# Per-block pooled sums on VectorE, and a re-spaced schedule for the front and last MLP work in the final step

A Trainium2 kernel in raw Bass, reviewed for correctness before it was run.

## The reference

~~~python
import numpy as np
import jax
import jax.numpy as jnp
def _softmax(x, axis=-1):
    return jax.nn.softmax(x, axis=axis)
def _gelu(x):
    return jax.nn.gelu(x, approximate=True)
def _silu(x):
    return jax.nn.silu(x)
def _sigmoid(x):
    return jax.nn.sigmoid(x)
def _layernorm(x, axis=-1, eps=1e-05):
    m = jnp.mean(x, axis=axis, keepdims=True)
    v = jnp.var(x, axis=axis, keepdims=True)
    return (x - m) / jnp.sqrt(v + eps)
def _scatter_add(tgt, idx, src, axis=0):
    return tgt.at[idx].add(src)
def _segment_sum(src, seg, n):
    return jax.ops.segment_sum(src, seg, n)
kernel_name = 'mk_dlrm_tower_d1_rec_r8_3a6445'
def setup_inputs(seed: int=0):
    np.random.seed(seed)
    _w = jnp.asarray
    def _rec_inputs():
        import jax
        import jax.numpy as jnp
        _tk = jax.random.key(seed)
        dense_ctx = jax.random.normal(jax.random.fold_in(_tk, 190), (512, 16), jnp.float32)
        ids = jnp.stack([jax.random.randint(jax.random.fold_in(_tk, 200 + f), (512,), 0, v, jnp.int32) for f, v in enumerate([1250, 1250, 12500, 1250, 125000, 1250, 1250, 12500, 125000, 1250, 125000, 1000, 1000, 125000, 1000, 125000, 1250, 1250, 1250, 125000, 1250, 1250, 12500, 12500, 12500, 12500, 125000, 125000, 1000, 1000, 1250, 125000, 125000, 12500, 1250, 125000, 1000, 12500, 1250])], axis=1)
        tbl_0 = 0.05 * jax.random.normal(jax.random.fold_in(_tk, 500 + 0), (1250, 16), jnp.float32)
        tbl_1 = 0.05 * jax.random.normal(jax.random.fold_in(_tk, 500 + 1), (1250, 16), jnp.float32)
        tbl_2 = 0.05 * jax.random.normal(jax.random.fold_in(_tk, 500 + 2), (12500, 16), jnp.float32)
        tbl_3 = 0.05 * jax.random.normal(jax.random.fold_in(_tk, 500 + 3), (1250, 16), jnp.float32)
        tbl_4 = 0.05 * jax.random.normal(jax.random.fold_in(_tk, 500 + 4), (125000, 16), jnp.float32)
        tbl_5 = 0.05 * jax.random.normal(jax.random.fold_in(_tk, 500 + 5), (1250, 16), jnp.float32)
        tbl_6 = 0.05 * jax.random.normal(jax.random.fold_in(_tk, 500 + 6), (1250, 16), jnp.float32)
        tbl_7 = 0.05 * jax.random.normal(jax.random.fold_in(_tk, 500 + 7), (12500, 16), jnp.float32)
        tbl_8 = 0.05 * jax.random.normal(jax.random.fold_in(_tk, 500 + 8), (125000, 16), jnp.float32)
        tbl_9 = 0.05 * jax.random.normal(jax.random.fold_in(_tk, 500 + 9), (1250, 16), jnp.float32)
        tbl_10 = 0.05 * jax.random.normal(jax.random.fold_in(_tk, 500 + 10), (125000, 16), jnp.float32)
        tbl_11 = 0.05 * jax.random.normal(jax.random.fold_in(_tk, 500 + 11), (1000, 16), jnp.float32)
        tbl_12 = 0.05 * jax.random.normal(jax.random.fold_in(_tk, 500 + 12), (1000, 16), jnp.float32)
        tbl_13 = 0.05 * jax.random.normal(jax.random.fold_in(_tk, 500 + 13), (125000, 16), jnp.float32)
        tbl_14 = 0.05 * jax.random.normal(jax.random.fold_in(_tk, 500 + 14), (1000, 16), jnp.float32)
        tbl_15 = 0.05 * jax.random.normal(jax.random.fold_in(_tk, 500 + 15), (125000, 16), jnp.float32)
        tbl_16 = 0.05 * jax.random.normal(jax.random.fold_in(_tk, 500 + 16), (1250, 16), jnp.float32)
        tbl_17 = 0.05 * jax.random.normal(jax.random.fold_in(_tk, 500 + 17), (1250, 16), jnp.float32)
        tbl_18 = 0.05 * jax.random.normal(jax.random.fold_in(_tk, 500 + 18), (1250, 16), jnp.float32)
        tbl_19 = 0.05 * jax.random.normal(jax.random.fold_in(_tk, 500 + 19), (125000, 16), jnp.float32)
        tbl_20 = 0.05 * jax.random.normal(jax.random.fold_in(_tk, 500 + 20), (1250, 16), jnp.float32)
        tbl_21 = 0.05 * jax.random.normal(jax.random.fold_in(_tk, 500 + 21), (1250, 16), jnp.float32)
        tbl_22 = 0.05 * jax.random.normal(jax.random.fold_in(_tk, 500 + 22), (12500, 16), jnp.float32)
        tbl_23 = 0.05 * jax.random.normal(jax.random.fold_in(_tk, 500 + 23), (12500, 16), jnp.float32)
        tbl_24 = 0.05 * jax.random.normal(jax.random.fold_in(_tk, 500 + 24), (12500, 16), jnp.float32)
        tbl_25 = 0.05 * jax.random.normal(jax.random.fold_in(_tk, 500 + 25), (12500, 16), jnp.float32)
        tbl_26 = 0.05 * jax.random.normal(jax.random.fold_in(_tk, 500 + 26), (125000, 16), jnp.float32)
        tbl_27 = 0.05 * jax.random.normal(jax.random.fold_in(_tk, 500 + 27), (125000, 16), jnp.float32)
        tbl_28 = 0.05 * jax.random.normal(jax.random.fold_in(_tk, 500 + 28), (1000, 16), jnp.float32)
        tbl_29 = 0.05 * jax.random.normal(jax.random.fold_in(_tk, 500 + 29), (1000, 16), jnp.float32)
        tbl_30 = 0.05 * jax.random.normal(jax.random.fold_in(_tk, 500 + 30), (1250, 16), jnp.float32)
        tbl_31 = 0.05 * jax.random.normal(jax.random.fold_in(_tk, 500 + 31), (125000, 16), jnp.float32)
        tbl_32 = 0.05 * jax.random.normal(jax.random.fold_in(_tk, 500 + 32), (125000, 16), jnp.float32)
        tbl_33 = 0.05 * jax.random.normal(jax.random.fold_in(_tk, 500 + 33), (12500, 16), jnp.float32)
        tbl_34 = 0.05 * jax.random.normal(jax.random.fold_in(_tk, 500 + 34), (1250, 16), jnp.float32)
        tbl_35 = 0.05 * jax.random.normal(jax.random.fold_in(_tk, 500 + 35), (125000, 16), jnp.float32)
        tbl_36 = 0.05 * jax.random.normal(jax.random.fold_in(_tk, 500 + 36), (1000, 16), jnp.float32)
        tbl_37 = 0.05 * jax.random.normal(jax.random.fold_in(_tk, 500 + 37), (12500, 16), jnp.float32)
        tbl_38 = 0.05 * jax.random.normal(jax.random.fold_in(_tk, 500 + 38), (1250, 16), jnp.float32)
        _rk = jax.random.fold_in(_tk, 7)
        W_top1 = 0.0606339 * jax.random.normal(jax.random.fold_in(_tk, 801), (272, 512), jnp.float32)
        W_top2 = 0.0441942 * jax.random.normal(jax.random.fold_in(_tk, 802), (512, 256), jnp.float32)
        W_top3 = 0.0625 * jax.random.normal(jax.random.fold_in(_tk, 803), (256, 1), jnp.float32)
        b_top1 = jnp.zeros((512,), jnp.float32)
        b_top2 = jnp.zeros((256,), jnp.float32)
        return (dense_ctx, ids, tbl_0, tbl_1, tbl_2, tbl_3, tbl_4, tbl_5, tbl_6, tbl_7, tbl_8, tbl_9, tbl_10, tbl_11, tbl_12, tbl_13, tbl_14, tbl_15, tbl_16, tbl_17, tbl_18, tbl_19, tbl_20, tbl_21, tbl_22, tbl_23, tbl_24, tbl_25, tbl_26, tbl_27, tbl_28, tbl_29, tbl_30, tbl_31, tbl_32, tbl_33, tbl_34, tbl_35, tbl_36, tbl_37, tbl_38, W_top1, b_top1, W_top2, b_top2, W_top3)
    dense_ctx, ids, tbl_0, tbl_1, tbl_2, tbl_3, tbl_4, tbl_5, tbl_6, tbl_7, tbl_8, tbl_9, tbl_10, tbl_11, tbl_12, tbl_13, tbl_14, tbl_15, tbl_16, tbl_17, tbl_18, tbl_19, tbl_20, tbl_21, tbl_22, tbl_23, tbl_24, tbl_25, tbl_26, tbl_27, tbl_28, tbl_29, tbl_30, tbl_31, tbl_32, tbl_33, tbl_34, tbl_35, tbl_36, tbl_37, tbl_38, W_top1, b_top1, W_top2, b_top2, W_top3 = _rec_inputs()
    def _L0_rec_setup():
        import jax, jax.numpy as jnp
        import numpy as np
        B, M, D = (1024, 39, 16)
        S1, S2 = (128, 128)
        def _cin_layer(x0, xk, W, b):
            out = jnp.einsum('bhd,bmd,shm->bsd', xk, x0, W) + b[None, :, None]
            return jax.nn.relu(out)
        key = jax.random.key(seed)
        k0, k1, k2 = jax.random.split(key, 3)
        x0 = jax.random.normal(k0, (B, M, D), dtype=jnp.float32)
        W1 = jax.random.normal(k1, (S1, M, M), dtype=jnp.float32) * 0.05
        b1 = jnp.zeros((S1,), dtype=jnp.float32)
        W2 = jax.random.normal(k2, (S2, S1, M), dtype=jnp.float32) * 0.05
        b2 = jnp.zeros((S2,), dtype=jnp.float32)
        return {'x0': x0, 'W1': W1, 'b1': b1, 'W2': W2, 'b2': b2}
    _L0_rec_all = _L0_rec_setup()
    _L0_rec_in = {k: v for k, v in _L0_rec_all.items() if k in ('W1', 'b1', 'W2', 'b2')}
    del _L0_rec_all
    return {'dense_ctx': dense_ctx, 'ids': ids, 'tbl_0': tbl_0, 'tbl_1': tbl_1, 'tbl_2': tbl_2, 'tbl_3': tbl_3, 'tbl_4': tbl_4, 'tbl_5': tbl_5, 'tbl_6': tbl_6, 'tbl_7': tbl_7, 'tbl_8': tbl_8, 'tbl_9': tbl_9, 'tbl_10': tbl_10, 'tbl_11': tbl_11, 'tbl_12': tbl_12, 'tbl_13': tbl_13, 'tbl_14': tbl_14, 'tbl_15': tbl_15, 'tbl_16': tbl_16, 'tbl_17': tbl_17, 'tbl_18': tbl_18, 'tbl_19': tbl_19, 'tbl_20': tbl_20, 'tbl_21': tbl_21, 'tbl_22': tbl_22, 'tbl_23': tbl_23, 'tbl_24': tbl_24, 'tbl_25': tbl_25, 'tbl_26': tbl_26, 'tbl_27': tbl_27, 'tbl_28': tbl_28, 'tbl_29': tbl_29, 'tbl_30': tbl_30, 'tbl_31': tbl_31, 'tbl_32': tbl_32, 'tbl_33': tbl_33, 'tbl_34': tbl_34, 'tbl_35': tbl_35, 'tbl_36': tbl_36, 'tbl_37': tbl_37, 'tbl_38': tbl_38, 'W_top1': W_top1, 'b_top1': b_top1, 'W_top2': W_top2, 'b_top2': b_top2, 'W_top3': W_top3, 'L0_rec_W1': _L0_rec_in['W1'], 'L0_rec_b1': _L0_rec_in['b1'], 'L0_rec_W2': _L0_rec_in['W2'], 'L0_rec_b2': _L0_rec_in['b2']}
def reference(dense_ctx, ids, tbl_0, tbl_1, tbl_2, tbl_3, tbl_4, tbl_5, tbl_6, tbl_7, tbl_8, tbl_9, tbl_10, tbl_11, tbl_12, tbl_13, tbl_14, tbl_15, tbl_16, tbl_17, tbl_18, tbl_19, tbl_20, tbl_21, tbl_22, tbl_23, tbl_24, tbl_25, tbl_26, tbl_27, tbl_28, tbl_29, tbl_30, tbl_31, tbl_32, tbl_33, tbl_34, tbl_35, tbl_36, tbl_37, tbl_38, W_top1, b_top1, W_top2, b_top2, W_top3, L0_rec_W1, L0_rec_b1, L0_rec_W2, L0_rec_b2):
    import jax
    import jax.numpy as jnp
    def _L0_rec_ref(x0, W1, b1, W2, b2):
        import jax, jax.numpy as jnp
        import numpy as np
        B, M, D = (1024, 39, 16)
        S1, S2 = (128, 128)
        def _cin_layer(x0, xk, W, b):
            out = jnp.einsum('bhd,bmd,shm->bsd', xk, x0, W) + b[None, :, None]
            return jax.nn.relu(out)
        x1 = _cin_layer(x0, x0, W1, b1)
        x2 = _cin_layer(x0, x1, W2, b2)
        p1 = x1.sum(axis=-1)
        p2 = x2.sum(axis=-1)
        return jnp.concatenate([p1, p2], axis=-1)
    e = jnp.stack([tbl_0[ids[:, 0]], tbl_1[ids[:, 1]], tbl_2[ids[:, 2]], tbl_3[ids[:, 3]], tbl_4[ids[:, 4]], tbl_5[ids[:, 5]], tbl_6[ids[:, 6]], tbl_7[ids[:, 7]], tbl_8[ids[:, 8]], tbl_9[ids[:, 9]], tbl_10[ids[:, 10]], tbl_11[ids[:, 11]], tbl_12[ids[:, 12]], tbl_13[ids[:, 13]], tbl_14[ids[:, 14]], tbl_15[ids[:, 15]], tbl_16[ids[:, 16]], tbl_17[ids[:, 17]], tbl_18[ids[:, 18]], tbl_19[ids[:, 19]], tbl_20[ids[:, 20]], tbl_21[ids[:, 21]], tbl_22[ids[:, 22]], tbl_23[ids[:, 23]], tbl_24[ids[:, 24]], tbl_25[ids[:, 25]], tbl_26[ids[:, 26]], tbl_27[ids[:, 27]], tbl_28[ids[:, 28]], tbl_29[ids[:, 29]], tbl_30[ids[:, 30]], tbl_31[ids[:, 31]], tbl_32[ids[:, 32]], tbl_33[ids[:, 33]], tbl_34[ids[:, 34]], tbl_35[ids[:, 35]], tbl_36[ids[:, 36]], tbl_37[ids[:, 37]], tbl_38[ids[:, 38]]], axis=1)
    z = _L0_rec_ref(e, L0_rec_W1, L0_rec_b1, L0_rec_W2, L0_rec_b2)
    z = z.reshape(z.shape[0], -1)
    h = jnp.concatenate([z, dense_ctx], axis=1)
    h = jnp.maximum(h @ W_top1 + b_top1, 0.0)
    h = jnp.maximum(h @ W_top2 + b_top2, 0.0)
    y = h @ W_top3
    return y
_drawn_inputs = setup_inputs
def setup_inputs(seed=0):
    import zlib
    import numpy as np
    out = dict(_drawn_inputs(seed))
    spreads = {'b_top1': (0.0, 0.1),
     'b_top2': (0.0, 0.1),
     'L0_rec_b1': (0.0, 0.1),
     'L0_rec_b2': (0.0, 0.1)}
    factors = {'tbl_0': 4.375,
     'tbl_1': 4.583,
     'tbl_2': 7.741,
     'tbl_3': 6.395,
     'tbl_4': 6.939,
     'tbl_5': 7.185,
     'tbl_6': 6.181,
     'tbl_7': 4.755,
     'tbl_8': 8.0,
     'tbl_9': 8.0,
     'tbl_10': 6.577,
     'tbl_11': 6.109,
     'tbl_12': 5.287,
     'tbl_14': 8.0,
     'tbl_15': 6.438,
     'tbl_16': 7.571,
     'tbl_17': 4.786,
     'tbl_18': 5.919,
     'tbl_19': 4.647,
     'tbl_20': 8.0,
     'tbl_21': 3.396,
     'tbl_22': 8.0,
     'tbl_23': 7.61,
     'tbl_24': 7.928,
     'tbl_25': 5.193,
     'tbl_26': 4.68,
     'tbl_27': 6.379,
     'tbl_28': 8.0,
     'tbl_29': 5.429,
     'tbl_30': 5.328,
     'tbl_31': 3.244,
     'tbl_32': 8.0,
     'tbl_33': 7.509,
     'tbl_34': 7.621,
     'tbl_35': 7.676,
     'tbl_36': 8.0,
     'tbl_37': 8.0,
     'tbl_38': 6.373,
     'tbl_13': 4.156}
    for name, (base, spread) in spreads.items():
        noise = np.random.default_rng([zlib.crc32(name.encode()), seed]).standard_normal(out[name].shape)
        drawn = base * np.exp(spread * noise) if base else spread * noise
        out[name] = jnp.asarray(drawn.astype(out[name].dtype))
    for name, factor in factors.items():
        out[name] = (out[name] * factor).astype(out[name].dtype)
    return out
~~~

## The kernel before

This version passed the check below.

~~~python
import concourse.bass as bass
from concourse import mybir
from contextlib import ExitStack
TABLES = 39
def build_tower(nc, dense_t, ids, tables, w1_fwd, w1_rev, b1, w2_t, b2, w_top1, b_top1, w_top2,
                b_top2, w_top3, y_out):
    F32, F32R, I32 = mybir.dt.float32, mybir.dt.float32r, mybir.dt.int32
    ALU = mybir.AluOpType
    ACT = mybir.ActivationFunctionType
    AX = mybir.AxisListType.X
    P = 128
    BATCH, FIELDS = ids.shape
    D = tables[0].shape[1]
    S = b1.shape[0]
    BLOCKS = BATCH // P
    TILES = 4
    STEPS_PER_BLOCK = D // TILES
    STEPS = BLOCKS * STEPS_PER_BLOCK
    LEAD = 2
    SHIFTS = (FIELDS + 1) // 2
    PAIRS = FIELDS * SHIFTS
    KS = P // FIELDS
    KR = KS * FIELDS
    KT = -(-SHIFTS // KS)
    k_rows = [min(KR, PAIRS - KR * t) for t in range(KT)]
    WIDE = FIELDS + SHIFTS - 1
    STEP_X0 = FIELDS * TILES
    NS = TILES * P
    PAIR = 2
    GM = 4
    KINDS = "AVAVAAVAAV"
    NG = len(KINDS)
    groups = [(g, min(GM, FIELDS - GM * g)) for g in range(NG)]
    V_GROUPS = [x for x in groups if KINDS[x[0]] == "V"]
    A_GROUPS = [x for x in groups if KINDS[x[0]] == "A"]
    NV, NA = len(V_GROUPS), len(A_GROUPS)
    V_OPS = sum(n for _, n in V_GROUPS)
    ADDS = NA - 2
    V_RING, A_RING = 2, 4
    assert (TILES * NV) % V_RING == 0 and (TILES * NA) % A_RING == 0
    assert KINDS[-1] == "V" and GM * NG >= FIELDS and all(n == GM for _, n in A_GROUPS)
    T_AT = 20
    STAGE_AT = T_AT - 3
    X0T_AT = T_AT + 2
    L1_AT = [11, 14, 18, 21, 25, 28, 32]
    PAIRS_AT = [at - 4 for at in L1_AT]
    RELU_AT = L1_AT[-1] + 1
    LO_AT = RELU_AT + 2
    P1_AT = 3
    FAR0_BY = "VAVVAAA"
    FINISH_AT = [(2, 1), (2, 2), (2, 3), (3, 0), (3, 1)]
    MLP_AT = [6, 9, 12, 15, 18, 22, 26, 30]
    RELUS_AT = [at + 2 for at in MLP_AT]
    LAST_MLP_AT = 34
    P1_SUM_AT, P2_SUM_AT = 5, 2
    HID1, HID2 = w_top1.shape[1], w_top2.shape[1]
    C1, C2 = HID1 // P, HID2 // P
    DENSE = dense_t.shape[0]
    assert len(MLP_AT) == 1 + C1 + C2 + 1 and C1 == A_RING and C2 == 2
    LAST = slice((BLOCKS - 1) * P, BLOCKS * P)
    FRONT = slice(0, (BLOCKS - 1) * P)
    NF = (BLOCKS - 1) * P
    ctx = ExitStack()
    with ctx:
        def sb(name, shape, dt=F32):
            return ctx.enter_context(nc.sbuf_tensor(name, shape, dt))
        def pb(name, shape):
            return ctx.enter_context(nc.psum_tensor(name, shape, F32))
        def sem(name):
            return ctx.enter_context(nc.semaphore(name))
        ids_sb = sb("ids_sb", [P, BLOCKS * FIELDS], I32)
        ids_blk = sb("ids_blk", [P, FIELDS], I32)
        rows = sb("rows", [P, WIDE * D])
        x0 = sb("x0", [P, STEPS * STEP_X0])
        factors0 = sb("factors0", [P, KT + 1, TILES * KR])
        x0_step = sb("x0_step", [P, STEP_X0])
        x0_t = sb("x0_t", [PAIR * FIELDS, TILES // PAIR, P])
        scratch = nc.dram_tensor("x0_scratch", (WIDE, NS), F32, kind="Internal").ap()
        near = sb("near", [KR, NS])
        far = sb("far", [KR, KT, NS])
        pairs = sb("pairs", [KR, KT, NS])
        ident = sb("ident", [P, P])
        ones = sb("ones", [P, P])
        w1f = sb("w1f", [KR, KT, S])
        w1r = sb("w1r", [KR, KT, S])
        w1s = sb("w1s", [KR, KT, S])
        w2 = sb("w2", [S, FIELDS * S])
        w2_hi = sb("w2_hi", [S, FIELDS * S], F32R)
        w2_lo = sb("w2_lo", [S, FIELDS * S], F32R)
        b1c = sb("b1c", [S, 1])
        b2r = sb("b2r", [P, S])
        x1 = sb("x1", [S, NS])
        x1_hi = sb("x1_hi", [S, NS], F32R)
        x1_lo = sb("x1_lo", [S, NS], F32R)
        prod = sb("prod", [P, NA, GM * S])
        psum_g = sb("psum_g", [P, 2, GM * S])
        acc = sb("acc", [P, 2, 2 * S])
        fold = sb("fold", [P, GM * S])
        total = sb("total", [P, S])
        p1 = sb("p1", [S, STEPS * P])
        p2 = sb("p2", [P, STEPS * S])
        p1_t = sb("p1_t", [S, BATCH])
        p2_n = sb("p2_n", [P, BLOCKS - 1, S])
        p2_t = sb("p2_t", [S, BATCH])
        dense = sb("dense", [DENSE, BATCH])
        wt1 = sb("wt1", [P, 2, HID1])
        wt1_dense = sb("wt1_dense", [DENSE, HID1])
        wt2 = sb("wt2", [P, C1, HID2])
        wt3 = sb("wt3", [P, C2])
        bt1 = sb("bt1", [P, C1])
        bt2 = sb("bt2", [P, C2])
        hid1 = sb("hid1", [P, C1, BATCH])
        hid2 = sb("hid2", [P, C2, BATCH])
        y_sb = sb("y_sb", [1, BATCH])
        yv = [pb(f"yv{i}", [P, GM * S]) for i in range(V_RING)]
        ya = [pb(f"ya{i}", [P, GM * S]) for i in range(A_RING)]
        x0_ps = pb("x0_ps", [P, NS])
        x1_ps = pb("x1_ps", [P, NS])
        far0_banks = yv + ya
        ids_in = sem("ids_in")
        w1_in = sem("w1_in")
        w2_in = sem("w2_in")
        bias_in = sem("bias_in")
        mlp_in = sem("mlp_in")
        ones_set = sem("ones_set")
        ident_set = sem("ident_set")
        ids_staged = sem("ids_staged")
        rows_in = sem("rows_in")
        x0_ready = sem("x0_ready")
        w1_fold = sem("w1_fold")
        w2_hi_set = sem("w2_hi_set")
        w2_lo_set = sem("w2_lo_set")
        wrap_set = sem("wrap_set")
        near0_laid = sem("near0_laid")
        far0_laid_a = sem("far0_laid_a")
        far0_laid_v = sem("far0_laid_v")
        near0_full = sem("near0_full")
        near0_set = sem("near0_set")
        far0_full = sem("far0_full")
        x0_staged = sem("x0_staged")
        x0t_full = sem("x0t_full")
        x0t_set = sem("x0t_set")
        scratch_in = sem("scratch_in")
        factors_in = sem("factors_in")
        pairs_done = sem("pairs_done")
        l1_done = sem("l1_done")
        x1_done = sem("x1_done")
        hi_done = sem("hi_done")
        lo_done = sem("lo_done")
        p1_done = sem("p1_done")
        ya_full = sem("ya_full")
        yv_full = sem("yv_full")
        prod_done = sem("prod_done")
        added = sem("added")
        macs = sem("macs")
        fold_a = sem("fold_a")
        fold_b = sem("fold_b")
        fold_c = sem("fold_c")
        fold_d = sem("fold_d")
        p2_done = sem("p2_done")
        p1_summed = sem("p1_summed")
        p2_summed = sem("p2_summed")
        p2t_full = sem("p2t_full")
        p2t_set = sem("p2t_set")
        h1_full = sem("h1_full")
        h1_set = sem("h1_set")
        h1_last_a = sem("h1_last_a")
        h1_last_v = sem("h1_last_v")
        h2_full = sem("h2_full")
        h2_set = sem("h2_set")
        h2_last_a = sem("h2_last_a")
        h2_last_v = sem("h2_last_v")
        y_full = sem("y_full")
        y_set = sem("y_set")
        y_stored = sem("y_stored")
        def factor0_rows(shift, n):
            return bass.AP(rows, (shift or 0) * D, [[WIDE * D, P], [1, TILES], [0 if shift is None else D, n],
                                                    [D, FIELDS]])
        def factor0_slot(slot, n):
            return factors0[:, slot, :].rearrange("p (q j m) -> p q j m", q=TILES, j=KS)[:, :, 0:n, :]
        def x0_scalar(i, q, m):
            return x0[:, bass.ds(i * STEP_X0 + (m * TILES + q), 1)]
        def w2_cols(w, g, n):
            return w[:, GM * g * S:(GM * g + n) * S]
        block = ctx.enter_context(nc.Block())
        @block.sync
        def _(sp):
            sp.dma_start(ids_sb[:].rearrange("p (k f) -> p k f", f=FIELDS),
                         ids.rearrange("(k p) f -> p k f", p=P)).then_inc(ids_in, 16)
            full = KR * (KT - 1)
            for dst, src in ((w1f, w1_fwd), (w1r, w1_rev)):
                sp.dma_start(dst[:, 0:KT - 1, :],
                             src[0:full, :].rearrange("(t p) s -> p t s", p=KR)).then_inc(w1_in, 16)
                sp.dma_start(dst[0:k_rows[-1], KT - 1, :], src[full:PAIRS, :]).then_inc(w1_in, 16)
            sp.dma_start(b1c[:], b1.rearrange("(s a) -> s a", a=1)).then_inc(bias_in, 16)
            sp.dma_start(b2r[:], b2.partition_broadcast(P)).then_inc(bias_in, 16)
            sp.dma_start(w2[:], w2_t).then_inc(w2_in, 16)
            sp.dma_start(dense[:], dense_t).then_inc(mlp_in, 16)
            sp.dma_start(wt1[:], w_top1[0:2 * P, :].rearrange("(k p) n -> p k n", p=P)).then_inc(mlp_in, 16)
            sp.dma_start(wt1_dense[:], w_top1[2 * P:2 * P + DENSE, :]).then_inc(mlp_in, 16)
            sp.dma_start(wt2[:], w_top2.rearrange("(k p) n -> p k n", p=P)).then_inc(mlp_in, 16)
            sp.dma_start(wt3[:], w_top3).then_inc(mlp_in, 16)
            sp.dma_start(bt1[:], b_top1).then_inc(mlp_in, 16)
            sp.dma_start(bt2[:], b_top2).then_inc(mlp_in, 16)
            def spread_factors(i):
                sp.wait_ge(x0t_set, i)
                for r in range(PAIR):
                    to = scratch.rearrange("f (j r b) -> f j r b", r=PAIR, b=P)[:, :, r, :]
                    of = x0_t[r * FIELDS:(r + 1) * FIELDS]
                    sp.dma_start(to[0:FIELDS], of).then_inc(scratch_in, 16)
                    sp.dma_start(to[FIELDS:WIDE], of[0:WIDE - FIELDS]).then_inc(scratch_in, 16)
                sp.wait_ge(scratch_in, i * (32 * PAIR))
                sp.wait_ge(l1_done, i)
                for j in range(KS):
                    part = slice(j * FIELDS, (j + 1) * FIELDS)
                    n = len(range(j, SHIFTS, KS))
                    src = bass.AP(scratch.tensor, j * NS, [[NS, FIELDS], [KS * NS, n], [1, NS]])
                    sp.dma_start(near[part, :], scratch[0:FIELDS, :]).then_inc(factors_in, 16)
                    sp.dma_start(far[part, 0:n, :], src).then_inc(factors_in, 16)
            with nc.sync.Fori(1, STEPS) as i:
                spread_factors(i)
            sp.wait_ge(y_set, 2)
            sp.dma_start(y_out.rearrange("b a -> a b"), y_sb[:]).then_inc(y_stored, 16)
            sp.wait_ge(y_stored, 16)
        @block.gpsimd
        def _(pool):
            def stage_ids(blk):
                nc.gpsimd.tensor_copy(ids_blk[:], ids_sb[:, bass.ds(blk * FIELDS, FIELDS)]).then_inc(ids_staged, 1)
                pool.wait_ge(ids_staged, blk + 1)
            def gather(fields):
                for f in fields:
                    nc.gpsimd.indirect_dma_start(
                        out=rows[:, f * D:(f + 1) * D], out_offset=None, in_=tables[f],
                        in_offset=bass.IndirectOffsetOnAxis(ap=ids_blk[:, f:f + 1], axis=0)).then_inc(rows_in, 16)
            def spread_x0(blk):
                pool.wait_ge(rows_in, (blk + 1) * (16 * FIELDS))
                n = STEPS_PER_BLOCK * STEP_X0
                nc.gpsimd.tensor_copy(
                    x0[:, bass.ds(blk * n, n)].rearrange("p (k f t) -> p k f t", k=STEPS_PER_BLOCK, t=TILES),
                    rows[:, 0:FIELDS * D].rearrange("p (f k t) -> p k f t", k=STEPS_PER_BLOCK, t=TILES)
                ).then_inc(x0_ready, STEPS_PER_BLOCK)
            def add_tile(i, q, fields=()):
                tile = i * TILES + q
                out = psum_g[:, q % 2, :]
                for j in range(ADDS):
                    pool.wait_ge(prod_done, tile * NA + (j + 2))
                    if j == 0:
                        if not (isinstance(i, int) and i == 0 and q < 2):
                            pool.wait_ge(fold_a, tile - 1)
                        before = prod[:, 0, :]
                    else:
                        pool.wait_ge(added, tile * ADDS + j)
                        before = out
                    nc.gpsimd.tensor_tensor(out, before, prod[:, j + 1, :], ALU.add).then_inc(added, 1)
                    gather(fields[j::ADDS])
            def steps_and_block(steps, blk, fields):
                tiles, n = len(steps) * TILES, len(fields)
                for k, i in enumerate(steps):
                    for q in range(TILES):
                        at = k * TILES + q
                        add_tile(i, q, fields[at * n // tiles:(at + 1) * n // tiles])
                spread_x0(blk)
            pool.wait_ge(ids_in, 16)
            stage_ids(0)
            gather(range(FIELDS))
            nc.gpsimd.memset(ones[:], 1.0).then_inc(ones_set, 1)
            pool.wait_ge(ones_set, 1)
            nc.gpsimd.affine_select(out=ident[:], in_=ones[:], compare_op=ALU.is_equal, fill=0.0, base=0,
                                    pattern=[[-1, P]], channel_multiplier=1).then_inc(ident_set, 1)
            spread_x0(0)
            pool.wait_ge(x0_ready, STEPS_PER_BLOCK)
            pool.wait_ge(x0_staged, 1)
            pool.wait_ge(near0_laid, 1)
            pool.wait_ge(far0_laid_a, FAR0_BY.count("A"))
            pool.wait_ge(far0_laid_v, FAR0_BY.count("V"))
            stage_ids(1)
            gather(range(FIELDS // 2))
            steps_and_block(range(STEPS_PER_BLOCK - LEAD), 1, range(FIELDS // 2, FIELDS))
            with nc.gpsimd.Fori(2, BLOCKS) as blk:
                pool.wait_ge(x0_ready, blk * STEPS_PER_BLOCK)
                stage_ids(blk)
                first = blk * STEPS_PER_BLOCK - (STEPS_PER_BLOCK + LEAD)
                steps_and_block([first + k for k in range(STEPS_PER_BLOCK)], blk, range(FIELDS))
            with nc.gpsimd.Fori(STEPS - STEPS_PER_BLOCK - LEAD, STEPS) as i:
                for q in range(TILES):
                    add_tile(i, q)
        @block.tensor
        def _(pe):
            def transpose_factor0(bank, slot, n):
                for q in range(TILES):
                    last = nc.tensor.transpose(bank[0:n, q * P:(q + 1) * P],
                                               factors0[:, slot, q * KR:q * KR + n], ident[:])
                return last
            def transpose_x0(i):
                pe.wait_ge(x0_staged, i)
                if not (isinstance(i, int) and i == 1):
                    pe.wait_ge(x0t_set, i - 1)
                n = PAIR * FIELDS
                for j in range(TILES // PAIR):
                    last = nc.tensor.transpose(x0_ps[0:n, j * P:(j + 1) * P], x0_step[:, j * n:(j + 1) * n], ident[:])
                last.then_inc(x0t_full, 1)
            def layer1(i, t):
                pe.wait_ge(pairs_done, i * KT + (t + 1))
                if t == 0 and not (isinstance(i, int) and i == 0):
                    pe.wait_ge(x1_done, i)
                n = k_rows[t]
                last = nc.tensor.matmul(x1_ps[:], w1s[0:n, t, :], pairs[0:n, t, :],
                                        start=(t == 0), stop=(t == KT - 1))
                if t == KT - 1:
                    last.then_inc(l1_done, 1)
            def layer2(i, q, g, n):
                tile = i * TILES + q
                static = isinstance(i, int)
                if KINDS[g] == "V":
                    k = V_GROUPS.index((g, n))
                    if not (static and tile * NV + k < V_RING):
                        back = k - V_RING
                        done = sum(m for _, m in V_GROUPS[:back % NV + 1]) + (back // NV) * V_OPS
                        pe.wait_ge(macs, tile * V_OPS + done)
                    bank, full = yv[(q * NV + k) % V_RING], yv_full
                else:
                    k = A_GROUPS.index((g, n))
                    if not (static and tile * NA + k < A_RING):
                        pe.wait_ge(prod_done, tile * NA + (k - A_RING + 1))
                    bank, full = ya[(q * NA + k) % A_RING], ya_full
                out = bank[:, 0:n * S]
                hi, lo = x1_hi[:, q * P:(q + 1) * P], x1_lo[:, q * P:(q + 1) * P]
                nc.tensor.matmul(out, hi, w2_cols(w2_hi, g, n), start=True, stop=False)
                nc.tensor.matmul(out, hi, w2_cols(w2_lo, g, n), start=False, stop=False)
                nc.tensor.matmul(out, lo, w2_cols(w2_hi, g, n), start=False, stop=True).then_inc(full, 1)
            def hidden1(out, c, rows_of, start, stop):
                for k, (w, x) in enumerate(rows_of):
                    last = nc.tensor.matmul(out, w[:, c * P:(c + 1) * P], x, start=start and k == 0,
                                            stop=stop and k == len(rows_of) - 1)
                return last
            def front_mlp(u):
                if u == 0:
                    pe.wait_ge(p2_summed, 1)
                    pe.wait_ge(x1_done, STEPS)
                    for k in range(BLOCKS - 1):
                        last = nc.tensor.transpose(x1_ps[:, k * P:(k + 1) * P], p2_n[:, k, :], ident[:])
                    last.then_inc(p2t_full, 1)
                elif u <= C1:
                    c = u - 1
                    if c == 0:
                        pe.wait_ge(mlp_in, 16 * 7)
                        pe.wait_ge(p1_summed, 1)
                        pe.wait_ge(p2t_set, 1)
                        pe.wait_ge(x0t_set, STEPS - 1)
                    if c >= 2:
                        pe.wait_ge(h1_set, c - 1)
                    hidden1((x0_ps, x1_ps)[c % 2][:, 0:NF], c,
                            ((wt1[:, 0, :], p1_t[:, FRONT]), (wt1_dense, dense[:, FRONT]),
                             (wt1[:, 1, :], p2_t[:, FRONT])), True, True).then_inc(h1_full, 1)
                elif u <= C1 + C2:
                    c = u - 1 - C1
                    if c == 0:
                        pe.wait_ge(h1_set, C1)
                    for k in range(C1):
                        last = nc.tensor.matmul((x0_ps, x1_ps)[c % 2][:, 0:NF], wt2[:, k, c * P:(c + 1) * P],
                                                hid1[:, k, FRONT], start=(k == 0), stop=(k == C1 - 1))
                    last.then_inc(h2_full, 1)
                else:
                    pe.wait_ge(h2_set, C2)
                    for k in range(C2):
                        last = nc.tensor.matmul(x0_ps[0:1, 0:NF], wt3[:, k:k + 1], hid2[:, k, FRONT],
                                                start=(k == 0), stop=(k == C2 - 1))
                    last.then_inc(y_full, 1)
            def last_mlp_begun():
                pe.wait_ge(y_set, 1)
                pe.wait_ge(p2_done, (STEPS - 1) * TILES)
                for i in range(STEPS - STEPS_PER_BLOCK, STEPS - 1):
                    nc.tensor.matmul(x0_ps[:, 0:P], p2[:, i * S:(i + 1) * S], ident[:],
                                     start=(i == STEPS - STEPS_PER_BLOCK), stop=False)
            def last_mlp():
                for c in range(C1):
                    pe.wait_ge(prod_done, STEPS * TILES * NA - (A_RING - 1 - c))
                    hidden1(ya[c][:, 0:P], c, ((wt1[:, 0, :], p1_t[:, LAST]), (wt1_dense, dense[:, LAST])),
                            True, False)
                pe.wait_ge(p2_done, STEPS * TILES)
                nc.tensor.matmul(x0_ps[:, 0:P], p2[:, (STEPS - 1) * S:STEPS * S], ident[:], start=False,
                                 stop=True).then_inc(p2t_full, 1)
                pe.wait_ge(p2t_set, 2)
                for c in range(C1):
                    hidden1(ya[c][:, 0:P], c, ((wt1[:, 1, :], p2_t[:, LAST]),), False,
                            True).then_inc(h1_full, 1)
                for k in range(C1):
                    if k % 2 == 0:
                        pe.wait_ge(h1_last_a, k // 2 + 1)
                    else:
                        pe.wait_ge(h1_last_v, k // 2 + 1)
                    for c in range(C2):
                        last = nc.tensor.matmul((x1_ps, yv[0])[c][:, 0:P], wt2[:, k, c * P:(c + 1) * P], hid1[:, k, LAST],
                                                start=(k == 0), stop=(k == C1 - 1))
                        if k == C1 - 1:
                            last.then_inc(h2_full, 1)
                for k in range(C2):
                    if k % 2 == 0:
                        pe.wait_ge(h2_last_a, k // 2 + 1)
                    else:
                        pe.wait_ge(h2_last_v, k // 2 + 1)
                    last = nc.tensor.matmul(x0_ps[0:1, 0:P], wt3[:, k:k + 1], hid2[:, k, LAST],
                                            start=(k == 0), stop=(k == C2 - 1))
                last.then_inc(y_full, 1)
            def step(i, ahead):
                for q in range(TILES):
                    if q == 0:
                        pe.wait_ge(lo_done, i * 2 + 1)
                    if q == TILES - 1:
                        pe.wait_ge(lo_done, i * 2 + 2)
                    for g, n in groups:
                        layer2(i, q, g, n)
                        at = q * NG + g
                        if ahead > 1 and at == T_AT:
                            transpose_x0(i + 2)
                        if ahead > 0 and at in L1_AT:
                            layer1(i + 1, L1_AT.index(at))
                        if ahead == 0 and at in MLP_AT:
                            front_mlp(MLP_AT.index(at))
                        if ahead == 0 and at == LAST_MLP_AT:
                            last_mlp_begun()
            pe.wait_ge(ident_set, 1)
            pe.wait_ge(near0_laid, 1)
            transpose_factor0(x1_ps, KT, KR).then_inc(near0_full, 1)
            pe.wait_ge(w1_fold, 2)
            for t in range(KT):
                if FAR0_BY[t] == "V":
                    pe.wait_ge(far0_laid_v, FAR0_BY[:t + 1].count("V"))
                else:
                    pe.wait_ge(far0_laid_a, FAR0_BY[:t + 1].count("A"))
                if t >= len(far0_banks):
                    pe.wait_ge(pairs_done, t - len(far0_banks) + 1)
                transpose_factor0(far0_banks[t % len(far0_banks)], t, k_rows[t]).then_inc(far0_full, 1)
                if t == 2:
                    transpose_x0(1)
                if t == 3:
                    pe.wait_ge(near0_set, 1)
                if t >= 3:
                    layer1(0, t - 3)
            for t in range(KT - 3, KT):
                layer1(0, t)
            pe.wait_ge(w2_hi_set, 1)
            pe.wait_ge(w2_lo_set, 1)
            step(0, 2)
            with nc.tensor.Fori(1, STEPS - 2) as i:
                step(i, 2)
            step(STEPS - 2, 1)
            step(STEPS - 1, 0)
            last_mlp()
        @block.scalar
        def _(act):
            def stage_x0(i):
                if isinstance(i, int) and i == 1:
                    act.wait_ge(rows_in, 16 * FIELDS)
                    of = rows[:, 0:FIELDS * D].rearrange("p (f d) -> p f d", d=D)[:, :, TILES:2 * TILES]
                else:
                    act.wait_ge(x0_ready, i + 1)
                    act.wait_ge(x0t_full, i - 1)
                    of = x0[:, bass.ds(i * STEP_X0, STEP_X0)].rearrange("p (f t) -> p f t", t=TILES)
                nc.scalar.copy(x0_step[:].rearrange("p (t f) -> p f t", t=TILES), of).then_inc(x0_staged, 1)
            def copy_x0t(i):
                act.wait_ge(x0t_full, i)
                if not (isinstance(i, int) and i == 1):
                    act.wait_ge(scratch_in, (i - 1) * (32 * PAIR))
                    act.wait_ge(factors_in, (i - 1) * (32 * KS))
                nc.scalar.copy(x0_t[:].rearrange("p j b -> p (j b)"),
                               x0_ps[0:PAIR * FIELDS, 0:TILES // PAIR * P]).then_inc(x0t_set, 1)
            def relu_x1(i):
                act.wait_ge(l1_done, i + 1)
                if not (isinstance(i, int) and i == 0):
                    act.wait_ge(lo_done, i * 2)
                    act.wait_ge(p1_done, i)
                nc.scalar.activation(x1[:], x1_ps[:], ACT.Relu, bias=b1c[:, 0:1]).then_inc(x1_done, 1)
            def split_hi(i, part):
                cols = slice(0, NS - P) if part == 0 else slice(NS - P, NS)
                act.wait_ge(x1_done, i + 1)
                if not (isinstance(i, int) and i == 0):
                    act.wait_ge(yv_full, i * (TILES * NV) - (NV if part == 0 else 0))
                nc.scalar.copy(x1_hi[:, cols], x1[:, cols]).then_inc(hi_done, 1)
            def products(i, q, k):
                g, n = A_GROUPS[k]
                tile = i * TILES + q
                act.wait_ge(ya_full, tile * NA + (k + 1))
                if not (isinstance(i, int) and tile == 0):
                    if k <= ADDS:
                        act.wait_ge(added, (tile - 1) * ADDS + max(k, 1))
                    else:
                        act.wait_ge(fold_a, tile)
                bank = ya[(q * NA + k) % A_RING]
                for j in range(n):
                    last = nc.scalar.activation(prod[:, k, j * S:(j + 1) * S], bank[:, j * S:(j + 1) * S],
                                                ACT.Copy, scale=x0_scalar(i, q, GM * g + j))
                last.then_inc(prod_done, 1)
            def front_mlp(u):
                bank = (x0_ps, x1_ps)[(u - 1) % 2]
                if u == 0:
                    act.wait_ge(p2t_full, 1)
                    nc.scalar.copy(p2_t[:, FRONT], x1_ps[:, 0:NF]).then_inc(p2t_set, 1)
                elif u <= C1:
                    c = u - 1
                    act.wait_ge(h1_full, c + 1)
                    nc.scalar.activation(hid1[:, c, FRONT], bank[:, 0:NF], ACT.Relu,
                                         bias=bt1[:, c:c + 1]).then_inc(h1_set, 1)
                elif u <= C1 + C2:
                    c = u - 1 - C1
                    act.wait_ge(h2_full, c + 1)
                    nc.scalar.activation(hid2[:, c, FRONT], bank[:, 0:NF], ACT.Relu,
                                         bias=bt2[:, c:c + 1]).then_inc(h2_set, 1)
                else:
                    act.wait_ge(y_full, 1)
                    nc.scalar.copy(y_sb[:, FRONT], x0_ps[0:1, 0:NF]).then_inc(y_set, 1)
            def last_mlp():
                act.wait_ge(p2t_full, 2)
                nc.scalar.copy(p2_t[:, LAST], x0_ps[:, 0:P]).then_inc(p2t_set, 1)
                for c in range(0, C1, 2):
                    act.wait_ge(h1_full, C1 + c + 1)
                    nc.scalar.activation(hid1[:, c, LAST], ya[c][:, 0:P], ACT.Relu,
                                         bias=bt1[:, c:c + 1]).then_inc(h1_last_a, 1)
                for c in range(0, C2, 2):
                    act.wait_ge(h2_full, C2 + c + 1)
                    nc.scalar.activation(hid2[:, c, LAST], (x1_ps, yv[0])[c][:, 0:P], ACT.Relu,
                                         bias=bt2[:, c:c + 1]).then_inc(h2_last_a, 1)
                act.wait_ge(y_full, 2)
                nc.scalar.copy(y_sb[:, LAST], x0_ps[0:1, 0:P]).then_inc(y_set, 1)
            def step(i, ahead):
                for q in range(TILES):
                    for g, n in groups:
                        if KINDS[g] == "A":
                            products(i, q, A_GROUPS.index((g, n)))
                        at = q * NG + g
                        if ahead > 1 and at == STAGE_AT:
                            stage_x0(i + 2)
                        if ahead > 1 and at == X0T_AT:
                            copy_x0t(i + 2)
                        if ahead > 0 and at == RELU_AT:
                            relu_x1(i + 1)
                            split_hi(i + 1, 0)
                        if ahead == 0 and at in RELUS_AT:
                            front_mlp(RELUS_AT.index(at))
                if ahead > 0:
                    split_hi(i + 1, 1)
            act.wait_ge(w2_in, 16)
            nc.scalar.copy(w2_hi[:], w2[:]).then_inc(w2_hi_set, 1)
            act.wait_ge(rows_in, 16 * FIELDS)
            nc.scalar.copy(factor0_slot(KT, KS), factor0_rows(None, KS)).then_inc(near0_laid, 1)
            act.wait_ge(wrap_set, 1)
            for t in range(KT):
                if FAR0_BY[t] == "A":
                    n = k_rows[t] // FIELDS
                    nc.scalar.copy(factor0_slot(t, n), factor0_rows(KS * t, n)).then_inc(far0_laid_a, 1)
                if t == 1:
                    act.wait_ge(near0_full, 1)
                    nc.scalar.copy(near[:], x1_ps[0:KR, :]).then_inc(near0_set, 1)
                    stage_x0(1)
                if t == KT - 2:
                    copy_x0t(1)
            act.wait_ge(bias_in, 32)
            relu_x1(0)
            split_hi(0, 0)
            split_hi(0, 1)
            act.wait_ge(x0_ready, 1)
            step(0, 2)
            with nc.scalar.Fori(1, STEPS - 2) as i:
                step(i, 2)
            step(STEPS - 2, 1)
            step(STEPS - 1, 0)
            last_mlp()
        @block.vector
        def _(dve):
            def multiply_pairs(i, t):
                n = k_rows[t]
                if isinstance(i, int) and i == 0:
                    if t == 0:
                        dve.wait_ge(near0_set, 1)
                    dve.wait_ge(far0_full, t + 1)
                    far_t = far0_banks[t % len(far0_banks)][0:n, :]
                else:
                    if t == 0:
                        dve.wait_ge(factors_in, i * (32 * KS))
                        dve.wait_ge(l1_done, i)
                    far_t = far[0:n, t, :]
                nc.vector.tensor_tensor(pairs[0:n, t, :], near[0:n, :], far_t, ALU.mult).then_inc(pairs_done, 1)
            def split_lo(i, part):
                cols = slice(0, NS - P) if part == 0 else slice(NS - P, NS)
                dve.wait_ge(hi_done, i * 2 + (part + 1))
                nc.vector.tensor_tensor(x1_lo[:, cols], x1[:, cols], x1_hi[:, cols], ALU.subtract).then_inc(lo_done, 1)
            def sum_x1(i):
                dve.wait_ge(x1_done, i + 1)
                nc.vector.tensor_reduce(p1[:, bass.ds(i * P, P)], x1[:].rearrange("s (q b) -> s b q", b=P),
                                        AX, ALU.add).then_inc(p1_done, 1)
            def mac_group(i, q, k, first):
                g, n = V_GROUPS[k]
                tile = i * TILES + q
                dve.wait_ge(yv_full, tile * NV + (k + 1))
                bank = yv[(q * NV + k) % V_RING]
                for j in range(n):
                    op = sum(m for _, m in V_GROUPS[:k]) + j
                    half = acc[:, q % 2, (op % 2) * S:(op % 2 + 1) * S]
                    y = bank[:, j * S:(j + 1) * S]
                    x = x0_scalar(i, q, GM * g + j)
                    if op == 0:
                        nc.vector.scalar_tensor_tensor(out=half, in0=y, scalar=x, in1=b2r[:], op0=ALU.mult,
                                                       op1=ALU.add).then_inc(macs, 1)
                    elif op == 1:
                        nc.vector.tensor_scalar(half, y, x, None, ALU.mult).then_inc(macs, 1)
                    else:
                        dve.wait_ge(macs, tile * V_OPS + (op - 1))
                        nc.vector.scalar_tensor_tensor(out=half, in0=y, scalar=x, in1=half, op0=ALU.mult,
                                                       op1=ALU.add).then_inc(macs, 1)
                    if (k, j) in FINISH_AT and not (first and q == 0):
                        part = FINISH_AT.index((k, j))
                        if q > 0:
                            finish_tile(i, q - 1, part)
                        else:
                            finish_tile(i - 1, TILES - 1, part)
            def finish_tile(i, q, part):
                tile = i * TILES + q
                begun = isinstance(i, int) and tile == 0
                if part == 0:
                    dve.wait_ge(added, (tile + 1) * ADDS)
                    dve.wait_ge(prod_done, (tile + 1) * NA)
                    if not begun:
                        dve.wait_ge(fold_d, tile)
                    nc.vector.tensor_tensor(fold[:], psum_g[:, q % 2, :], prod[:, NA - 1, :], ALU.add).then_inc(fold_a, 1)
                if part == 1:
                    dve.wait_ge(fold_a, tile + 1)
                    nc.vector.tensor_tensor(fold[:, 0:2 * S], fold[:, 0:2 * S], fold[:, 2 * S:4 * S], ALU.add).then_inc(fold_b, 1)
                if part == 2:
                    dve.wait_ge(fold_b, tile + 1)
                    dve.wait_ge(macs, (tile + 1) * V_OPS)
                    nc.vector.tensor_tensor(fold[:, 0:2 * S], fold[:, 0:2 * S], acc[:, q % 2, :], ALU.add).then_inc(fold_c, 1)
                if part == 3:
                    dve.wait_ge(fold_c, tile + 1)
                    if not begun:
                        dve.wait_ge(p2_done, tile)
                    nc.vector.tensor_tensor(total[:], fold[:, 0:S], fold[:, S:2 * S], ALU.add).then_inc(fold_d, 1)
                if part == 4:
                    dve.wait_ge(fold_d, tile + 1)
                    out = p2[:, bass.ds(i * S, S)]
                    if q == 0:
                        nc.vector.tensor_scalar(out, total[:], 0.0, None, ALU.max).then_inc(p2_done, 1)
                    else:
                        dve.wait_ge(p2_done, tile)
                        nc.vector.scalar_tensor_tensor(out=out, in0=total[:], scalar=0.0, in1=out, op0=ALU.max,
                                                       op1=ALU.add).then_inc(p2_done, 1)
            def last_mlp():
                for c in range(1, C1, 2):
                    dve.wait_ge(h1_full, C1 + c + 1)
                    nc.vector.tensor_scalar(hid1[:, c, LAST], ya[c][:, 0:P], bt1[:, c:c + 1], 0.0,
                                            ALU.add, ALU.max).then_inc(h1_last_v, 1)
                for c in range(1, C2, 2):
                    dve.wait_ge(h2_full, C2 + c + 1)
                    nc.vector.tensor_scalar(hid2[:, c, LAST], (x1_ps, yv[0])[c][:, 0:P], bt2[:, c:c + 1], 0.0,
                                            ALU.add, ALU.max).then_inc(h2_last_v, 1)
            def step(i, first, ahead):
                for q in range(TILES):
                    for g, n in groups:
                        if KINDS[g] == "V":
                            mac_group(i, q, V_GROUPS.index((g, n)), first)
                        at = q * NG + g
                        if at == P1_AT:
                            sum_x1(i)
                        if ahead > 0 and at in PAIRS_AT:
                            multiply_pairs(i + 1, PAIRS_AT.index(at))
                        if ahead > 0 and at == LO_AT:
                            split_lo(i + 1, 0)
                        if ahead == 0 and at == P1_SUM_AT:
                            dve.wait_ge(p1_done, STEPS)
                            nc.vector.tensor_reduce(p1_t[:].rearrange("s (k b) -> s k b", b=P),
                                                    p1[:].rearrange("s (k j b) -> s k b j", k=BLOCKS, b=P),
                                                    AX, ALU.add).then_inc(p1_summed, 1)
                        if ahead == 0 and at == P2_SUM_AT:
                            front = slice(0, (BLOCKS - 1) * STEPS_PER_BLOCK * S)
                            dve.wait_ge(p2_done, (BLOCKS - 1) * STEPS_PER_BLOCK * TILES)
                            nc.vector.tensor_reduce(p2_n[:], p2[:, front].rearrange("p (k j s) -> p k s j",
                                                                                    k=BLOCKS - 1, s=S),
                                                    AX, ALU.add).then_inc(p2_summed, 1)
                if ahead > 0:
                    split_lo(i + 1, 1)
            dve.wait_ge(w1_in, 16 * 4)
            nc.vector.tensor_tensor(w1s[:, 0:KT - 1, :], w1f[:, 0:KT - 1, :], w1r[:, 0:KT - 1, :],
                                    ALU.add).then_inc(w1_fold, 1)
            dve.wait_ge(w1_fold, 1)
            nc.vector.tensor_copy(w1s[0:FIELDS, 0, :], w1f[0:FIELDS, 0, :])
            nc.vector.tensor_tensor(w1s[0:k_rows[-1], KT - 1, :], w1f[0:k_rows[-1], KT - 1, :],
                                    w1r[0:k_rows[-1], KT - 1, :], ALU.add).then_inc(w1_fold, 1)
            dve.wait_ge(w2_hi_set, 1)
            nc.vector.tensor_tensor(w2_lo[:], w2[:], w2_hi[:], ALU.subtract).then_inc(w2_lo_set, 1)
            dve.wait_ge(bias_in, 32)
            dve.wait_ge(rows_in, 16 * FIELDS)
            nc.vector.tensor_copy(rows[:, FIELDS * D:WIDE * D],
                                  rows[:, 0:(WIDE - FIELDS) * D]).then_inc(wrap_set, 1)
            dve.wait_ge(wrap_set, 1)
            for t in range(KT):
                if FAR0_BY[t] == "V":
                    n = k_rows[t] // FIELDS
                    nc.vector.tensor_copy(factor0_slot(t, n), factor0_rows(KS * t, n)).then_inc(far0_laid_v, 1)
            for t in range(KT):
                multiply_pairs(0, t)
            split_lo(0, 0)
            split_lo(0, 1)
            dve.wait_ge(x0_ready, 1)
            step(0, True, 1)
            with nc.vector.Fori(1, STEPS - 1) as i:
                step(i, False, 1)
            step(STEPS - 1, False, 0)
            for part in range(len(FINISH_AT)):
                finish_tile(STEPS - 1, TILES - 1, part)
            last_mlp()
def kernel(**inputs):
    import numpy as np
    import concourse.bacc as bacc
    from concourse import mybir as mb
    from concourse.bass_utils import run_bass_kernel_spmd
    fields = TABLES
    shifts = (fields + 1) // 2
    m = np.tile(np.arange(fields), shifts)
    far = (m + np.repeat(np.arange(shifts), fields)) % fields
    w1 = np.asarray(inputs["L0_rec_W1"])
    def columns(a):
        return np.asarray(a).reshape(-1, 128).T
    arrays = {
        "dense_t": np.asarray(inputs["dense_ctx"]).T,
        "ids": inputs["ids"],
        **{f"tbl_{f}": inputs[f"tbl_{f}"] for f in range(fields)},
        "w1_fwd": w1[:, m, far].T,
        "w1_rev": w1[:, far, m].T,
        "b1": inputs["L0_rec_b1"],
        "w2_t": np.asarray(inputs["L0_rec_W2"]).transpose(1, 2, 0).reshape(128, -1),
        "b2": inputs["L0_rec_b2"],
        "w_top1": inputs["W_top1"], "b_top1": columns(inputs["b_top1"]),
        "w_top2": inputs["W_top2"], "b_top2": columns(inputs["b_top2"]),
        "w_top3": columns(inputs["W_top3"]),
    }
    arrays = {k: np.ascontiguousarray(a) for k, a in arrays.items()}
    batch = arrays["ids"].shape[0]
    nc = bacc.Bacc("TRN2", target_bir_lowering=False, num_devices=1)
    aps = {k: nc.dram_tensor(k, a.shape, mb.dt.from_np(a.dtype), kind="ExternalInput").ap() for k, a in arrays.items()}
    tables = [aps.pop(f"tbl_{f}") for f in range(fields)]
    y_out = nc.dram_tensor("y_out", (batch, 1), mb.dt.float32, kind="ExternalOutput").ap()
    build_tower(nc, tables=tables, y_out=y_out, **aps)
    result = run_bass_kernel_spmd(nc, [arrays], core_ids=[0])
    return result.results[0]["y_out"]
~~~

## The change

In the last step, the two large reductions that pool `p1` and `p2` held VectorE for a long stretch and delayed the layer-2 multiply-accumulates. The change cuts them into one reduction per block of 128 rows and slots them between groups: three for `p2_n` and four for `p1_t`. TensorE now waits for `BLOCKS - 1` and `BLOCKS` increments instead of one each. The front MLP stages in `MLP_AT` and `LAST_MLP_AT` move later, so that TensorE does not stall on the sums.

~~~diff
--- before.py
+++ after.py
@@ -48,12 +48,13 @@
     LO_AT = RELU_AT + 2
     P1_AT = 3
     FAR0_BY = "VAVVAAA"
     FINISH_AT = [(2, 1), (2, 2), (2, 3), (3, 0), (3, 1)]
-    MLP_AT = [6, 9, 12, 15, 18, 22, 26, 30]
+    MLP_AT = [10, 14, 17, 20, 23, 26, 29, 32]
     RELUS_AT = [at + 2 for at in MLP_AT]
-    LAST_MLP_AT = 34
-    P1_SUM_AT, P2_SUM_AT = 5, 2
+    LAST_MLP_AT = 35
+    P2_SUM_AT = [2, 5, 8]
+    P1_SUM_AT = [4, 6, 9, 10]
     HID1, HID2 = w_top1.shape[1], w_top2.shape[1]
     C1, C2 = HID1 // P, HID2 // P
     DENSE = dense_t.shape[0]
     assert len(MLP_AT) == 1 + C1 + C2 + 1 and C1 == A_RING and C2 == 2
@@ -334,18 +335,18 @@
                                             stop=stop and k == len(rows_of) - 1)
                 return last
             def front_mlp(u):
                 if u == 0:
-                    pe.wait_ge(p2_summed, 1)
+                    pe.wait_ge(p2_summed, BLOCKS - 1)
                     pe.wait_ge(x1_done, STEPS)
                     for k in range(BLOCKS - 1):
                         last = nc.tensor.transpose(x1_ps[:, k * P:(k + 1) * P], p2_n[:, k, :], ident[:])
                     last.then_inc(p2t_full, 1)
                 elif u <= C1:
                     c = u - 1
                     if c == 0:
                         pe.wait_ge(mlp_in, 16 * 7)
-                        pe.wait_ge(p1_summed, 1)
+                        pe.wait_ge(p1_summed, BLOCKS)
                         pe.wait_ge(p2t_set, 1)
                         pe.wait_ge(x0t_set, STEPS - 1)
                     if c >= 2:
                         pe.wait_ge(h1_set, c - 1)
@@ -642,8 +643,13 @@
                     else:
                         dve.wait_ge(p2_done, tile)
                         nc.vector.scalar_tensor_tensor(out=out, in0=total[:], scalar=0.0, in1=out, op0=ALU.max,
                                                        op1=ALU.add).then_inc(p2_done, 1)
+            def sum_steps(out, of, blk, done, per_step, summed):
+                dve.wait_ge(done, (blk + 1) * STEPS_PER_BLOCK * per_step)
+                n = STEPS_PER_BLOCK * P
+                nc.vector.tensor_reduce(out, of[:, blk * n:(blk + 1) * n].rearrange("p (j x) -> p x j", x=P),
+                                        AX, ALU.add).then_inc(summed, 1)
             def last_mlp():
                 for c in range(1, C1, 2):
                     dve.wait_ge(h1_full, C1 + c + 1)
                     nc.vector.tensor_scalar(hid1[:, c, LAST], ya[c][:, 0:P], bt1[:, c:c + 1], 0.0,
@@ -663,19 +669,14 @@
                         if ahead > 0 and at in PAIRS_AT:
                             multiply_pairs(i + 1, PAIRS_AT.index(at))
                         if ahead > 0 and at == LO_AT:
                             split_lo(i + 1, 0)
-                        if ahead == 0 and at == P1_SUM_AT:
-                            dve.wait_ge(p1_done, STEPS)
-                            nc.vector.tensor_reduce(p1_t[:].rearrange("s (k b) -> s k b", b=P),
-                                                    p1[:].rearrange("s (k j b) -> s k b j", k=BLOCKS, b=P),
-                                                    AX, ALU.add).then_inc(p1_summed, 1)
-                        if ahead == 0 and at == P2_SUM_AT:
-                            front = slice(0, (BLOCKS - 1) * STEPS_PER_BLOCK * S)
-                            dve.wait_ge(p2_done, (BLOCKS - 1) * STEPS_PER_BLOCK * TILES)
-                            nc.vector.tensor_reduce(p2_n[:], p2[:, front].rearrange("p (k j s) -> p k s j",
-                                                                                    k=BLOCKS - 1, s=S),
-                                                    AX, ALU.add).then_inc(p2_summed, 1)
+                        if ahead == 0 and at in P1_SUM_AT:
+                            sum_steps(p1_t[:, bass.ds(P * P1_SUM_AT.index(at), P)], p1, P1_SUM_AT.index(at),
+                                      p1_done, 1, p1_summed)
+                        if ahead == 0 and at in P2_SUM_AT:
+                            sum_steps(p2_n[:, P2_SUM_AT.index(at), :], p2, P2_SUM_AT.index(at),
+                                      p2_done, TILES, p2_summed)
                 if ahead > 0:
                     split_lo(i + 1, 1)
             dve.wait_ge(w1_in, 16 * 4)
             nc.vector.tensor_tensor(w1s[:, 0:KT - 1, :], w1f[:, 0:KT - 1, :], w1r[:, 0:KT - 1, :],
~~~

## The check

The check is the build for the chip, then a run in the instruction-level simulator with its race detector on. The run must end, and the outputs must be finite and agree with the reference within bounds. The ways it can end:

A. it passes
B. a data race: two accesses to the same memory (SBUF, PSUM or DRAM) that nothing orders, a PSUM bank conflict among them
C. a semaphore race: a wait that different increments can meet, or an increment or clear that is not ordered with a wait and can change what the wait sees
D. deadlock or hang: instructions wait on each other for ever, whether the build finds the cycle, the simulator stops, or the run times out
E. NaN or inf turns up in an output or on the way
F. wrong values: finite, but they differ from the reference by more than the check allows
G. a read of memory that was never written or still holds another tile's data, or an access out of bounds
H. the build refuses the kernel: no space, an operand or instruction that the hardware rules do not allow, or a check of the builder such as low-precision accumulation
I. the chip stops the program with an error

## The review, before the run

Sizes used: BLOCKS=4, STEPS=16, TILES=4, NG=10, NV=4, NA=6, ADDS=4. The code changed runs only in step 15 (`ahead == 0`), whose tiles are 60 to 63 and whose slots `at` run from 0 to 39.

**Sum counts.** `sum_steps` waits `(blk + 1) * STEPS_PER_BLOCK * per_step`.
- For `p1` the waits are 4, 8, 12 and 16, at slots 4, 6, 9 and 10. The sixteenth `p1_done` comes from `sum_x1(15)` at `P1_AT = 3`, earlier in the same queue, so none can hang.
- For `p2` the waits are 16, 32 and 48, at slots 2, 5 and 8. On entering step 15, `p2_done` is already 59, because of the earlier steps' tiles only tile 59 finishes inside it.
- Both semaphores are raised by VectorE alone, in order, so a count names a definite set of writes.

**Same-engine reads.** The `p1` reduction of block 3 reads what slot 3 wrote, and the wait for 16 covers it. The `p2` reductions read columns 0 to 1535. The interleaved `finish_tile(14, 3, …)` writes columns 1792 to 1919, so there is no overlap.

**Consumers.** `p2_n` is read by the transposes after `pe.wait_ge(p2_summed, BLOCKS - 1)`, which is three reductions. `p1_t` is read after `pe.wait_ge(p1_summed, BLOCKS)`, which is four. The later `p1_t[:, LAST]` read follows that wait in TensorE's program. Neither buffer is rewritten. A stale wait of 1 would have raced, but both waits were updated.

**Indices and layout.** `n = STEPS_PER_BLOCK * P` is 512. Steps sit at `i * P` in `p1` and `i * S` in `p2`, with S equal to P. The view `p (j x) -> p x j` reduces the four steps into 128 columns, as the old form did. Outputs `p1_t[:, bass.ds(128k, 128)]` and `p2_n[:, k, :]` are [128, 128] and together cover all their columns. The summation order and fp32 dtype are unchanged.

**Deadlock.** The moved slots deserve the least trust, since TensorE blocks inside its layer-2 stream. ScalarE serves stage u at `MLP_AT + 2`: 12, 16, 19, 22, 25, 28, 31, 34.
- Slot 10 needs `p2_summed` 3, from VectorE slot 8, which needs TensorE only through slot 6.
- Slot 14 needs `p1_summed` 4 (VectorE slot 10, TensorE through 9) and `p2t_set` 1 (ScalarE slot 12, TensorE through 12).
- Slots 20 and 23 need `h1_set` 1 and 2, from ScalarE slots 16 and 19. ScalarE slot 18 needs `fold_a` 61, from VectorE slot 16, whose bank TensorE fills at slot 16.
- Slot 26 needs `h1_set` 4, from ScalarE slot 25. This gap is only one slot, but TensorE slot 25 is already issued.
- Slot 32 needs `h2_set` 2, from ScalarE slot 31. ScalarE slot 28 needs `fold_a` 62, from VectorE slot 26, and `layer2` for slot 26 is issued before `front_mlp(5)`.
- Slot 35 needs `y_set` 1, from ScalarE slot 34, whose inputs are TensorE slots 32 and 34, and `p2_done` 60, from VectorE slot 9.

Every edge points to an earlier slot, or to the same slot's `layer2`, which TensorE issues before that slot's MLP stage. GpSimd's `fold_a >= tile - 1` trails further and closes no cycle.

**PSUM reuse.** `x1_ps` is first overwritten after `x1_done` 16. Its second use follows `p2t_set` 1. `x0_ps` waits for `x0t_set` 15. Alternation is held by `h1_set` and `h2_set`, whose waits precede each rewrite. The accumulation opened at slot 35 in `x0_ps` follows the front output's read, and no other matmul writes that bank before `last_mlp` closes it. The bits-cleared-per-bank rule of the Trainium skill's page "PSUM — Partial Sum Buffer" is therefore kept.

**Build.** `MLP_AT` still has eight entries, as the assert requires. All `RELUS_AT` slots are below 40. The reduction's operand form matches `sum_x1`, and `bass.ds` with plain integers is already used. No new buffer or semaphore is added.

Chances: A 95%, B 1.5%, C 0.5%, D 1%, E 0.3%, F 0.7%, G 0.3%, H 0.5%, I 0.2%.

Forecast: A

## The result

The version passed the check.

## Which parts matter

Each of these was run through the same check:

- the change without its part at lines 338 to 338 (from `pe.wait_ge(p2_summed, 1)`) of the kernel before: failed with a data race ("RaceCondition: Single-core race (core 0) / READ(p2_n) without proper synchronization with prior op WRITE(p2_n) which is DVE instruction #1374, but this READ is only synchronized with DVE instructions through #1371. / Prior Instruction I-4602 : DVE TensorReduce wait:S[p2_done]>=32 out=[dt.float32@p2_n_set+128:[[384, 128], [1, 128]]] in=[dt.float32@p2_set+512:[[2048, 128], [1, 128], [128, 4]]] op=AluOpType.add axis=AxisListType.X  update:S[p2_summed]++1")
- the change without its part at lines 347 to 347 (from `pe.wait_ge(p1_summed, 1)`) of the kernel before: failed with a data race ("RaceCondition: Single-core race (core 0) / READ(p1_t) without proper synchronization with prior op WRITE(p1_t) which is DVE instruction #1389, but this READ is only synchronized with DVE instructions through #1388. / Prior Instruction I-4639 : DVE TensorReduce wait:S[p1_done]>=12 out=[dt.float32@p1_t_set+256:[[512, 128], [1, 128]]] in=[dt.float32@p1_set+1024:[[2048, 128], [1, 128], [128, 4]]] op=AluOpType.add axis=AxisListType.X  update:S[p1_summed]++1")
- the change without its part at lines 667 to 677 (from `if ahead == 0 and at == P1_SUM_AT:`) of the kernel before: deadlocked ("DeadlockException: Deadlock detected! / simulate(): machine quiescent with 9 timeline(s) still parked — deadlock: /   core 0 I-1160: parked on SemWait { wait: SyncWait { sync_type: semaphore, id: 133, ant_name: Some("prod_done"), wait_mode: sem_ge_reg, wait_value: None, wait_reg: Some("Pool_tmp_1157") }, receive_overhead_ns: 8 }")

## Why

The change splits two reductions into seven. Each consumer must therefore wait for the last piece that it reads, and each piece must finish before VectorE needs something that a waiting TensorE holds back. Slots count from 0 in the last step, `step(STEPS - 1, 0)`.

**`p2_n`.** VectorE writes it at slots 2, 5 and 8. TensorE transposes it in `front_mlp(0)` at slot 10, after `pe.wait_ge(p2_summed, BLOCKS - 1)`.

With the old count of 1, the check reported a race on the reduction that waits for `S[p2_done]>=32`, which is block 1. It said the read was ordered only through DVE #1371, while the write is #1374. This fits the code. TensorE's `layer2` at slot 9 waits for `macs` up to the last operation of VectorE's slot 3. After that operation come `sum_x1`, the `p1` sum of slot 4 and the `p2` sum of slot 5: three instructions. The layer-2 traffic thus orders block 0 by itself but not blocks 1 and 2.

**`p1_t`.** Its sums stand at slots 4, 6, 9 and 10, and TensorE reads it at slot 14 after `pe.wait_ge(p1_summed, BLOCKS)`. With a count of 1, the reported race is on the block that waits for `p1_done>=12`, which is block 2. Blocks 0 and 1 were covered by another route: `layer2` at slot 13 waits for all the `macs` of the first tile, which end at VectorE's slot 9. The block-2 sum follows directly, and the message agrees: ordered through #1388, written by #1389. At slot 14 the reads take `FRONT`, blocks 0 to 2, and it is the raised count that covers block 2. Block 3 is `LAST`, first read in `last_mlp`; by then `layer2` at slot 16 has waited for `macs` of VectorE's slot 11, which follow its sum, so the full count is more than the slot-14 reads need.

**The VectorE branches.** `P1_SUM_AT` and `P2_SUM_AT` became lists. Leaving the old tests in place makes `at == P1_SUM_AT` compare an integer with a list, which is never true. No sum is then issued and `p2_summed` stays at 0.

In code order, TensorE issues `layer2` for slot 10 and then reaches the wait in `front_mlp(0)`. The sums that would release it, at VectorE's slots 2, 5 and 8, are absent. TensorE stops filling banks, ScalarE stops producing, and GpSimd waits on `prod_done`. The printed line shows only that GpSimd wait; the TensorE end of the chain is read from the code.

**Placement.** The third `p2` sum stands at VectorE's slot 8, and the last group VectorE needs before it is at slot 6. TensorE has issued that group before it blocks at slot 10. Moved to slot 11, the sum would follow a group that TensorE issues only after the wait, and the two would deadlock (not run). The fourth `p1` sum waits for 16 increments, and the sixteenth comes from `sum_x1` at slot 3. A slot before 3 would make VectorE wait on its own later instruction (not run).

**Values.** Each reduction takes 512 columns, `blk * n` to `(blk + 1) * n`, and the view `p (j x) -> p x j` adds the four steps for each column. This is the same partition of columns as before. The printed access pattern `[[2048, 128], [1, 128], [128, 4]]` with offset 512 or 1024 confirms it for block 1 of `p2` and block 2 of `p1`.

**Not settled.** No run omits the move of `MLP_AT` and `LAST_MLP_AT`. By the code, the old first slots would still find their sums. At slot 6 TensorE would wait for VectorE's slot 8, and at slot 9 for VectorE's slot 10, with the groups needed already issued. The move looks like scheduling rather than a condition of correctness, but that is not run. Whether the split saves time is not shown either.

## On a chip

A pass in the simulator does not show that the shorter reductions and later front stages save time on a chip; nothing shown measures it. The ordering of VectorE's reads of its own earlier `p1` and `p2` writes should carry over. The Trainium skill's page "VectorE: DVE Perf Modes" says program order alone does not make such a read safe, and the code waits on `p1_done` and `p2_done`.

## The review in hindsight

The forecast of A was right. The deciding step was under **Consumers**: both counts were matched to the number of reductions, with the remark "A stale wait of 1 would have raced, but both waits were updated." The two runs with the old counts confirm that remark for `p2_n` and `p1_t`.

The slot-by-slot deadlock walk was also sound. It named, for each wait of the moved TensorE stages on work of the last step, the VectorE or ScalarE slot that releases it and checked which layer-2 groups were already issued.

Two points were left thin. The review did not work out which blocks the `macs` waits already order, so it could not say which piece a stale count would expose. The GpSimd edge was closed with "trails further" rather than numbers. At slot 25, for example, ScalarE needs the first three of GpSimd's adds for tile 61, and these need `fold_a` 60, raised at VectorE's slot 6.

## What to carry to other kernels

When one producing instruction is split into several, check every consumer's wait against the count of the last piece that it reads. Waits meant for other data may order some of the pieces by chance, so a stale count can expose only the later ones. When a constant changes from a number to a list, change every test on it: an `==` left behind is silently false, and the missing increments can appear as a deadlock reported on another engine. Check that no instruction ahead of a piece in its queue needs, directly or through another engine, output that the waiting engine issues only after its wait.
